# A change to a kernel

A Trainium2 kernel in Tile for eight cores. Each change is traced through the code before it is run; then its result is given, and at the end why.

## The inputs

The reference program's inputs, by name, type and shape, before any split over the cores:

~~~text
x: bfloat16 [16, 128, 32, 32]
L0_conv_w_qkv: bfloat16 [1536, 128]
L0_conv_b_qkv: bfloat16 [1536]
L0_conv_w_out: bfloat16 [128, 512]
L0_conv_b_out: bfloat16 [128]
L1_conv_w1: bfloat16 [128, 128, 3, 3]
L1_conv_w2: bfloat16 [128, 128, 3, 3]
L1_conv_gamma1: bfloat16 [128]
L1_conv_beta1: bfloat16 [128]
L1_conv_gamma2: bfloat16 [128]
L1_conv_beta2: bfloat16 [128]
~~~

## The kernel

This version passes the check below.

~~~python
import concourse.bass as bass
import concourse.tile as tile
from concourse import mybir
from concourse.masks import make_identity
F32 = mybir.dt.float32
BF = mybir.dt.bfloat16
ALU = mybir.AluOpType
AF = mybir.ActivationFunctionType
AX = mybir.AxisListType
GROUPS = [list(range(8))]
MAGIC = 12582912.0
def input_shard_spec():
    return {"x": (("core_a", "core_b", "hbm"), None, None, None)}
def kernel(tc, ins, outs):
    nc = tc.nc
    x, out = ins["x"], outs[0]
    wqkv, bqkv = ins["L0_conv_w_qkv"], ins["L0_conv_b_qkv"]
    wout, bout = ins["L0_conv_w_out"], ins["L0_conv_b_out"]
    NH, C, N, MT = 4, 128, 1024, 8
    SC = 128 ** -0.5
    with tc.sbuf_pool(name="const", bufs=1) as cp, tc.sbuf_pool(name="work", bufs=2) as wp, \
         tc.sbuf_pool(name="pp", bufs=3) as ppool:
        xb = cp.tile([128, 2, N], BF, name="xb")
        wq = cp.tile([128, 12, 128], BF, name="wq")
        wo = cp.tile([128, 512], BF, name="wo")
        bq = cp.tile([12, 128], BF, name="bq")
        wc = [cp.tile([128, 1152], BF, name=f"wc{i}") for i in range(2)]
        ident = cp.tile([128, 128], BF, name="ident")
        vec = cp.tile([128, 5], BF, name="vec")
        w_r = wqkv.rearrange("(j p) c -> p j c", p=128)
        nc.sync.dma_start(out=wq[:, 0:3], in_=w_r[:, 0:3])
        nc.scalar.dma_start(out=xb[:, 0], in_=x[0].rearrange("c h w -> c (h w)"))
        nc.sync.dma_start(out=bq[:], in_=bqkv.rearrange("(j p) -> j p", p=128))
        nc.sync.dma_start(out=wo[:], in_=wout[:, :])
        nc.sync.dma_start(out=wq[:, 3:12], in_=w_r[:, 3:12])
        nc.sync.dma_start(out=xb[:, 1], in_=x[1].rearrange("c h w -> c (h w)"))
        for i, k in enumerate(("L1_conv_w1", "L1_conv_w2")):
            nc.sync.dma_start(out=wc[i][:], in_=ins[k].rearrange("o i h w -> o (i h w)"))
        for i, k in enumerate(("L0_conv_b_out", "L1_conv_gamma1", "L1_conv_beta1", "L1_conv_gamma2", "L1_conv_beta2")):
            nc.gpsimd.dma_start(out=vec[:, i:i + 1], in_=ins[k].rearrange("(p o) -> p o", o=1))
        make_identity(nc, ident[:])
        apad = [cp.tile([128, 34, 34], BF, name=f"apad{i}") for i in range(2)]
        bpad = [cp.tile([128, 34, 34], BF, name=f"bpad{i}") for i in range(2)]
        for t in apad + bpad:
            nc.gpsimd.memset(t[:], 128.0)
        vwa = cp.tile([128, 2, MT, NH, 129], BF, name="vwa")
        nc.gpsimd.memset(vwa[:, :, :, :, 128:129], 1.0)
        x1f = cp.tile([128, 2, N], F32, name="x1f")
        x1b = cp.tile([128, 2, N], BF, name="x1b")
        with tc.psum_pool(name="ps_s", bufs=2) as pss, tc.psum_pool(name="ps_u", bufs=1) as psu, \
             tc.psum_pool(name="ps_m", bufs=1) as psm:
            A = cp.tile([128, NH, 128], BF, name="A")
            WV = cp.tile([128, NH * 128], BF, name="WV")
            woT = cp.tile([128, NH, 128], BF, name="woT")
            bT = cp.tile([128, 12], BF, name="bT")
            tb = cp.tile([128, NH], F32, name="tb")
            yc = cp.tile([128, 1], F32, name="yc")
            pm = psm.tile([128, 512], BF, name="pm_b", tag="m")
            nc.tensor.transpose(pm[:, 0:12], bq[:], ident[0:12, 0:12])
            nc.vector.tensor_copy(out=bT[:], in_=pm[:, 0:12])
            pm = psm.tile([128, 512], F32, name="pm_a", tag="m")
            for h in range(NH):
                nc.tensor.matmul(pm[:, h * 128:(h + 1) * 128], wq[:, 3 * h], wq[:, 3 * h + 1], start=True, stop=True)
            nc.vector.tensor_copy(out=A[:], in_=pm[:].rearrange("p (h c) -> p h c", h=NH))
            pm = psm.tile([128, 512], F32, name="pm_tb", tag="m")
            for h in range(NH):
                nc.tensor.matmul(pm[:, h:h + 1], wq[:, 3 * h + 1], bT[:, 3 * h:3 * h + 1], start=True, stop=True)
            nc.vector.tensor_copy(out=tb[:], in_=pm[:, 0:NH])
            pm = psm.tile([128, 512], BF, name="pm_w", tag="m")
            wov = wo[:].rearrange("o (d h) -> o d h", h=NH)
            for h in range(NH):
                nc.tensor.transpose(pm[:, h * 128:(h + 1) * 128], wov[:, :, h], ident[:])
            nc.vector.tensor_copy(out=woT[:], in_=pm[:].rearrange("p (h c) -> p h c", h=NH))
            pm = psm.tile([128, 512], F32, name="pm_wv", tag="m")
            for h in range(NH):
                nc.tensor.matmul(pm[:, h * 128:(h + 1) * 128], wq[:, 3 * h + 2], woT[:, h], start=True, stop=True)
            nc.vector.tensor_copy(out=WV[:], in_=pm[:])
            pm = psm.tile([128, 512], F32, name="pm_y", tag="m")
            for h in range(NH):
                nc.tensor.matmul(pm[:, 0:1], woT[:, h], bT[:, 3 * h + 2:3 * h + 3], start=(h == 0), stop=(h == NH - 1))
            nc.vector.tensor_tensor(out=yc[:], in0=pm[:, 0:1], in1=vec[:, 0:1], op=ALU.add)
            for b in range(2):
                for mt in range(MT):
                    pm = psm.tile([128, 512], F32, name="pm_vw", tag="m")
                    nc.tensor.matmul(pm[:], xb[:, b, mt * 128:(mt + 1) * 128], WV[:], start=True, stop=True)
                    nc.vector.tensor_copy(out=vwa[:, b, mt, :, 0:128], in_=pm[:].rearrange("p (h c) -> p h c", h=NH))
                acc = wp.tile([128, MT, 128], F32, name="acc")
                accb = wp.tile([128, MT, 128], BF, name="accb")
                for h in range(NH):
                    t = wp.tile([128, N], BF, name="t")
                    for j in range(2):
                        pm = psm.tile([128, 512], F32, name="pm_t", tag="m")
                        nc.tensor.matmul(pm[:], A[:, h], xb[:, b, j * 512:(j + 1) * 512], start=True, stop=True)
                        nc.vector.tensor_scalar(out=t[:, j * 512:(j + 1) * 512], in0=pm[:], scalar1=tb[:, h:h + 1], scalar2=None, op0=ALU.add)
                    us = [psu.tile([128, 3, 129], F32, name=f"u{g}") for g in range(3)]
                    for mt in range(MT):
                        s = pss.tile([128, N], F32, name="s")
                        for j in range(2):
                            nc.tensor.matmul(s[:, j * 512:(j + 1) * 512], xb[:, b, mt * 128:(mt + 1) * 128], t[:, j * 512:(j + 1) * 512], start=True, stop=True)
                        p = ppool.tile([128, N], BF, name="p")
                        nc.scalar.activation(out=p[:], in_=s[:], func=AF.Exp, scale=SC)
                        for nt in range(MT):
                            nc.tensor.matmul(us[nt // 3][:, nt % 3], p[:, nt * 128:(nt + 1) * 128], vwa[:, b, mt, h], start=(mt == 0 and nt % 3 == 0), stop=(mt == MT - 1), skip_group_check=True)
                    rc = wp.tile([128, MT], F32, name="rc")
                    for nt in range(MT):
                        u = us[nt // 3]
                        nc.vector.reciprocal(out=rc[:, nt:nt + 1], in_=u[:, nt % 3, 128:129])
                        if h == 0:
                            nc.vector.tensor_scalar(out=acc[:, nt], in0=u[:, nt % 3, 0:128], scalar1=rc[:, nt:nt + 1], scalar2=None, op0=ALU.mult)
                        else:
                            dst = accb if h == NH - 1 else acc
                            nc.vector.scalar_tensor_tensor(out=dst[:, nt], in0=u[:, nt % 3, 0:128], scalar=rc[:, nt:nt + 1], in1=acc[:, nt], op0=ALU.mult, op1=ALU.add)
                for j in range(2):
                    pm = psm.tile([128, 512], BF, name="pm_tr", tag="m")
                    for k in range(4):
                        nc.tensor.transpose(pm[:, k * 128:(k + 1) * 128], accb[:, j * 4 + k], ident[:])
                    nc.vector.scalar_tensor_tensor(out=x1f[:, b, j * 512:(j + 1) * 512], in0=pm[:], scalar=yc[:], in1=xb[:, b, j * 512:(j + 1) * 512], op0=ALU.add, op1=ALU.add)
                    q = wp.tile([128, 512], BF, name="q")
                    nc.vector.tensor_scalar(out=q[:], in0=x1f[:, b, j * 512:(j + 1) * 512], scalar1=15.0, scalar2=128.0, op0=ALU.mult, op1=ALU.add)
                    nc.vector.tensor_scalar(out=apad[b][:, 1 + j * 16:17 + j * 16, 1:33], in0=q[:].rearrange("p (a c) -> p a c", c=32), scalar1=128.0, scalar2=143.0, op0=ALU.max, op1=ALU.min)
                nc.gpsimd.tensor_copy(out=x1b[:, b], in_=x1f[:, b])
        wT = [cp.tile([128, 9, 128], BF, name=f"wT{i}") for i in range(2)]
        al = []
        from concourse import bass_isa
        with tc.psum_pool(name="ps_w", bufs=1) as psw, tc.psum_pool(name="ps_c", bufs=1) as psc:
            for i in range(2):
                mx = cp.tile([128, 1], F32, name=f"mx{i}")
                nc.vector.tensor_reduce(out=mx[:], in_=wc[i][:], axis=AX.X, op=ALU.max, apply_absolute_value=True)
                a_ = cp.tile([128, 1], F32, name=f"al{i}")
                nc.gpsimd.partition_all_reduce(a_[:], mx[:], 128, bass_isa.ReduceOp.max)
                nc.vector.tensor_scalar(out=a_[:], in0=a_[:], scalar1=1e-12, scalar2=None, op0=ALU.add)
                al.append(a_)
                wf = wp.tile([128, 1152], F32, name="wf")
                rb = cp.tile([128, 1], BF, name=f"rb{i}")
                rr = cp.tile([128, 5], F32, name=f"rr{i}")
                r, rh, rl, e1, e2 = (rr[:, q:q + 1] for q in range(5))
                nc.vector.reciprocal(out=r, in_=a_[:])
                nc.vector.tensor_copy(out=rb[:], in_=r)
                nc.vector.tensor_copy(out=rh, in_=rb[:])
                nc.vector.tensor_tensor(out=rl, in0=r, in1=rh, op=ALU.subtract)
                nc.vector.tensor_scalar(out=e1, in0=rh, scalar1=a_[:], scalar2=1.0, op0=ALU.mult, op1=ALU.subtract)
                nc.vector.scalar_tensor_tensor(out=e2, in0=rl, scalar=a_[:], in1=e1, op0=ALU.mult, op1=ALU.add)
                nc.vector.tensor_scalar(out=e2, in0=e2, scalar1=r, scalar2=None, op0=ALU.mult)
                nc.vector.tensor_tensor(out=rl, in0=rl, in1=e2, op=ALU.subtract)
                nc.vector.tensor_scalar(out=wf[:], in0=wc[i][:], scalar1=rl, scalar2=None, op0=ALU.mult)
                nc.vector.scalar_tensor_tensor(out=wf[:], in0=wc[i][:], scalar=rh, in1=wf[:], op0=ALU.mult, op1=ALU.add)
                nc.vector.tensor_scalar(out=wf[:], in0=wf[:], scalar1=1.0, scalar2=-1.0, op0=ALU.min, op1=ALU.max)
                wqt = wp.tile([128, 9, 128], BF, name="wqt")
                nc.vector.tensor_scalar(out=wf[:], in0=wf[:], scalar1=7.0, scalar2=MAGIC, op0=ALU.mult, op1=ALU.add)
                nc.vector.tensor_scalar(out=wqt[:], in0=wf[:].rearrange("p (c t) -> p t c", t=9), scalar1=MAGIC, scalar2=None, op0=ALU.subtract)
                pw = psw.tile([128, 9, 128], BF, name="pw")
                for k in range(9):
                    nc.tensor.transpose(pw[:, k], wqt[:, k], ident[:])
                nc.vector.tensor_copy(out=wT[i][:], in_=pw[:])
            def conv(src, w, nm):
                st = cp.tile([128, 4, 6], F32, name=f"st_{nm}")
                accs = []
                for b in range(2):
                    for j in range(2):
                        ps = psc.tile([128, 512], F32, name=f"c{b}{j}")
                        for k in range(9):
                            dy, dx = divmod(k, 3)
                            nc.tensor.matmul(ps[:], w[:, k], src[b][:, j * 16 + dy:j * 16 + dy + 16, dx:dx + 32], start=(k == 0), stop=(k == 8))
                        nc.vector.bn_stats(out=st[:, 2 * b + j], in_=ps[:])
                        accs.append(ps)
                ag = cp.tile([128, 8, 24], F32, name=f"ag_{nm}")
                with tc.collective(replica_groups=GROUPS, shared_outs=[ag[:]], sems=1) as cc:
                    (recv,) = cc.sems
                    cc.remote_dma_broadcast_einops(ag[:], st[:].rearrange("p a b -> p (a b)"), remote_sem=recv, repeat="R p f -> S p R f")
                    cc.wait_inc(recv, 16, acquire=[ag[:]])
                mv = cp.tile([128, 2], F32, name=f"mv_{nm}")
                nc.vector.bn_aggr(out=mv[:], in_=ag[:].rearrange("p a b -> p (a b)"))
                return accs, mv
            def affine(mv, i, mul, add, nm):
                gm, bt = vec[:, 1 + 2 * i:2 + 2 * i], vec[:, 2 + 2 * i:3 + 2 * i]
                s = cp.tile([128, 8], F32, name=f"aff_{nm}")
                sc, sc2, r, k, b2 = (s[:, q:q + 1] for q in range(5))
                nc.vector.tensor_scalar(out=sc, in0=al[i][:], scalar1=1.0 / 105.0, scalar2=None, op0=ALU.mult)
                nc.vector.tensor_tensor(out=sc2, in0=sc, in1=sc, op=ALU.mult)
                nc.vector.tensor_scalar(out=b2, in0=bt, scalar1=mul, scalar2=add, op0=ALU.mult, op1=ALU.add)
                nc.vector.scalar_tensor_tensor(out=sc, in0=sc, scalar=mul, in1=gm, op0=ALU.mult, op1=ALU.mult)
                nc.vector.tensor_scalar(out=r, in0=mv[:, 1:2], scalar1=sc2, scalar2=1e-5, op0=ALU.mult, op1=ALU.add)
                nc.scalar.activation(out=r, in_=r, func=AF.Sqrt)
                nc.vector.reciprocal(out=r, in_=r)
                nc.vector.tensor_tensor(out=r, in0=r, in1=sc, op=ALU.mult)
                nc.vector.scalar_tensor_tensor(out=k, in0=mv[:, 0:1], scalar=r, in1=b2, op0=ALU.mult, op1=ALU.subtract)
                nc.vector.tensor_scalar(out=k, in0=k, scalar1=-1.0, scalar2=None, op0=ALU.mult)
                return r, k
            accs, mv = conv(apad, wT[0], "1")
            r, k = affine(mv, 0, 15.0, 128.0, "1")
            for b in range(2):
                for j in range(2):
                    q = wp.tile([128, 512], BF, name="q")
                    nc.scalar.activation(out=q[:], in_=accs[2 * b + j][:], func=AF.Identity, scale=r, bias=k)
                    nc.vector.tensor_scalar(out=bpad[b][:, 1 + j * 16:17 + j * 16, 1:33], in0=q[:].rearrange("p (a c) -> p a c", c=32), scalar1=128.0, scalar2=143.0, op0=ALU.max, op1=ALU.min)
            accs, mv = conv(bpad, wT[1], "2")
            r, k = affine(mv, 1, 1.0, 0.0, "2")
            fin = cp.tile([128, 2, N], BF, name="fin")
            for b in range(2):
                for j in range(2):
                    tmp = wp.tile([128, 512], F32, name="tmp")
                    nc.scalar.activation(out=tmp[:], in_=accs[2 * b + j][:], func=AF.Identity, scale=r, bias=k)
                    nc.vector.tensor_tensor(out=fin[:, b, j * 512:(j + 1) * 512], in0=tmp[:], in1=x1f[:, b, j * 512:(j + 1) * 512], op=ALU.add)
            ev = cp.tile([128, 8, 2 * N], BF, name="ev")
            with tc.collective(replica_groups=GROUPS, shared_outs=[ev[:]], sems=1) as cc:
                (recv,) = cc.sems
                cc.remote_dma_broadcast_einops(ev[:], fin[:].rearrange("p a b -> p (a b)"), remote_sem=recv, repeat="R p f -> S p R f")
                cc.wait_inc(recv, 16, acquire=[ev[:]])
            for g in range(4):
                eng = nc.sync if g % 2 == 0 else nc.scalar
                eng.dma_start(out=out[g * 4:(g + 1) * 4].rearrange("b c h w -> c b (h w)"), in_=ev[:, g * 2:(g + 1) * 2].rearrange("p r (b f) -> p (r b) f", b=2))
~~~

## The check

Each version is built for the chip and then run in the instruction-level simulator with its race detector on. The run must end, and the outputs must be finite and agree with the reference within bounds. A version can fail by a data race, a semaphore race, a deadlock, NaN or inf, wrong values, a read of memory that it has not written, or a refusal by the build. The simulator fills memory that was never written with NaN and refuses most reads of bytes that still belong to an earlier tile. Tile gives a tile its slot at its first write; tiles of one tag take their slots in the order in which the code first writes them, while other ready work may be reordered; a deadlock over slots is found when the kernel is built. The race detector takes semaphore waits and drains, with what follows from them, as order. Queue order serves between TensorE's matmuls and transposes, except in the row-tile case below; on another engine it does not order a compute instruction's write after an earlier compute instruction's read, whatever the distance. It also counts as data races, when nothing orders them, two engines on one PSUM bank and 32-partition quadrant, reads included; two matmuls from different row tiles of one tiling mode into one bank and quadrant; and two Pool instructions in which different Q7 cores both read or both write the same 16 partitions, the cores being counted from each operand's start partition. A wait on an engine's compute instruction covers its earlier compute instructions. Most reads of SBUF or PSUM bytes last written under another tensor's name are refused, padding included.

## Change 1, to the kernel above

~~~diff
--- before.py
+++ after.py
@@ -7,205 +7,336 @@
 ALU = mybir.AluOpType
 AF = mybir.ActivationFunctionType
 AX = mybir.AxisListType
+ET = mybir.EngineType
 GROUPS = [list(range(8))]
 MAGIC = 12582912.0
+NH, C, N, MT = 4, 128, 1024, 8
+SC = 128 ** -0.5
+NG = [(0, 3), (3, 3), (6, 2)]
+DEPTH = 3
 def input_shard_spec():
     return {"x": (("core_a", "core_b", "hbm"), None, None, None)}
 def kernel(tc, ins, outs):
     nc = tc.nc
+    with tc.sbuf_pool(name="const", bufs=1) as cp, tc.sbuf_pool(name="work", bufs=2) as wp, \
+         tc.sbuf_pool(name="pp", bufs=6) as ppool, tc.psum_pool(name="ps_s", bufs=4) as pss, \
+         tc.psum_pool(name="ps_u", bufs=2) as psu, tc.psum_pool(name="ps_m", bufs=2) as psm:
+        every = [cp.tile([128, 8, 2 * N], BF, name=n) for n in ("x1all", "rawall")]
+        ags = [cp.tile([128, 8, 3], F32, name=f"ag{i}") for i in range(2)]
+        with tc.collective(replica_groups=GROUPS, shared_outs=[t[:] for t in every + ags], sems=8) as cc:
+            with tc.manual_schedule(engines={ET.PE, ET.Activation, ET.DVE, ET.SP}):
+                _body(tc, nc, ins, outs, cp, wp, ppool, pss, psu, psm, every, ags, cc)
+def _body(tc, nc, ins, outs, cp, wp, ppool, pss, psu, psm, every, ags, cc):
     x, out = ins["x"], outs[0]
-    wqkv, bqkv = ins["L0_conv_w_qkv"], ins["L0_conv_b_qkv"]
-    wout, bout = ins["L0_conv_w_out"], ins["L0_conv_b_out"]
-    NH, C, N, MT = 4, 128, 1024, 8
-    SC = 128 ** -0.5
-    with tc.sbuf_pool(name="const", bufs=1) as cp, tc.sbuf_pool(name="work", bufs=2) as wp, \
-         tc.sbuf_pool(name="pp", bufs=3) as ppool:
-        xb = cp.tile([128, 2, N], BF, name="xb")
-        wq = cp.tile([128, 12, 128], BF, name="wq")
-        wo = cp.tile([128, 512], BF, name="wo")
-        bq = cp.tile([12, 128], BF, name="bq")
-        wc = [cp.tile([128, 1152], BF, name=f"wc{i}") for i in range(2)]
-        ident = cp.tile([128, 128], BF, name="ident")
-        vec = cp.tile([128, 5], BF, name="vec")
-        w_r = wqkv.rearrange("(j p) c -> p j c", p=128)
-        nc.sync.dma_start(out=wq[:, 0:3], in_=w_r[:, 0:3])
-        nc.scalar.dma_start(out=xb[:, 0], in_=x[0].rearrange("c h w -> c (h w)"))
-        nc.sync.dma_start(out=bq[:], in_=bqkv.rearrange("(j p) -> j p", p=128))
-        nc.sync.dma_start(out=wo[:], in_=wout[:, :])
-        nc.sync.dma_start(out=wq[:, 3:12], in_=w_r[:, 3:12])
-        nc.sync.dma_start(out=xb[:, 1], in_=x[1].rearrange("c h w -> c (h w)"))
-        for i, k in enumerate(("L1_conv_w1", "L1_conv_w2")):
-            nc.sync.dma_start(out=wc[i][:], in_=ins[k].rearrange("o i h w -> o (i h w)"))
-        for i, k in enumerate(("L0_conv_b_out", "L1_conv_gamma1", "L1_conv_beta1", "L1_conv_gamma2", "L1_conv_beta2")):
-            nc.gpsimd.dma_start(out=vec[:, i:i + 1], in_=ins[k].rearrange("(p o) -> p o", o=1))
-        make_identity(nc, ident[:])
-        apad = [cp.tile([128, 34, 34], BF, name=f"apad{i}") for i in range(2)]
-        bpad = [cp.tile([128, 34, 34], BF, name=f"bpad{i}") for i in range(2)]
-        for t in apad + bpad:
-            nc.gpsimd.memset(t[:], 128.0)
-        vwa = cp.tile([128, 2, MT, NH, 129], BF, name="vwa")
-        nc.gpsimd.memset(vwa[:, :, :, :, 128:129], 1.0)
-        x1f = cp.tile([128, 2, N], F32, name="x1f")
-        x1b = cp.tile([128, 2, N], BF, name="x1b")
-        with tc.psum_pool(name="ps_s", bufs=2) as pss, tc.psum_pool(name="ps_u", bufs=1) as psu, \
-             tc.psum_pool(name="ps_m", bufs=1) as psm:
-            A = cp.tile([128, NH, 128], BF, name="A")
-            WV = cp.tile([128, NH * 128], BF, name="WV")
-            woT = cp.tile([128, NH, 128], BF, name="woT")
-            bT = cp.tile([128, 12], BF, name="bT")
-            tb = cp.tile([128, NH], F32, name="tb")
-            yc = cp.tile([128, 1], F32, name="yc")
-            pm = psm.tile([128, 512], BF, name="pm_b", tag="m")
-            nc.tensor.transpose(pm[:, 0:12], bq[:], ident[0:12, 0:12])
-            nc.vector.tensor_copy(out=bT[:], in_=pm[:, 0:12])
-            pm = psm.tile([128, 512], F32, name="pm_a", tag="m")
-            for h in range(NH):
-                nc.tensor.matmul(pm[:, h * 128:(h + 1) * 128], wq[:, 3 * h], wq[:, 3 * h + 1], start=True, stop=True)
-            nc.vector.tensor_copy(out=A[:], in_=pm[:].rearrange("p (h c) -> p h c", h=NH))
-            pm = psm.tile([128, 512], F32, name="pm_tb", tag="m")
-            for h in range(NH):
-                nc.tensor.matmul(pm[:, h:h + 1], wq[:, 3 * h + 1], bT[:, 3 * h:3 * h + 1], start=True, stop=True)
-            nc.vector.tensor_copy(out=tb[:], in_=pm[:, 0:NH])
-            pm = psm.tile([128, 512], BF, name="pm_w", tag="m")
-            wov = wo[:].rearrange("o (d h) -> o d h", h=NH)
-            for h in range(NH):
-                nc.tensor.transpose(pm[:, h * 128:(h + 1) * 128], wov[:, :, h], ident[:])
-            nc.vector.tensor_copy(out=woT[:], in_=pm[:].rearrange("p (h c) -> p h c", h=NH))
-            pm = psm.tile([128, 512], F32, name="pm_wv", tag="m")
-            for h in range(NH):
-                nc.tensor.matmul(pm[:, h * 128:(h + 1) * 128], wq[:, 3 * h + 2], woT[:, h], start=True, stop=True)
-            nc.vector.tensor_copy(out=WV[:], in_=pm[:])
-            pm = psm.tile([128, 512], F32, name="pm_y", tag="m")
-            for h in range(NH):
-                nc.tensor.matmul(pm[:, 0:1], woT[:, h], bT[:, 3 * h + 2:3 * h + 3], start=(h == 0), stop=(h == NH - 1))
-            nc.vector.tensor_tensor(out=yc[:], in0=pm[:, 0:1], in1=vec[:, 0:1], op=ALU.add)
-            for b in range(2):
-                for mt in range(MT):
-                    pm = psm.tile([128, 512], F32, name="pm_vw", tag="m")
-                    nc.tensor.matmul(pm[:], xb[:, b, mt * 128:(mt + 1) * 128], WV[:], start=True, stop=True)
-                    nc.vector.tensor_copy(out=vwa[:, b, mt, :, 0:128], in_=pm[:].rearrange("p (h c) -> p h c", h=NH))
-                acc = wp.tile([128, MT, 128], F32, name="acc")
-                accb = wp.tile([128, MT, 128], BF, name="accb")
-                for h in range(NH):
-                    t = wp.tile([128, N], BF, name="t")
-                    for j in range(2):
-                        pm = psm.tile([128, 512], F32, name="pm_t", tag="m")
-                        nc.tensor.matmul(pm[:], A[:, h], xb[:, b, j * 512:(j + 1) * 512], start=True, stop=True)
-                        nc.vector.tensor_scalar(out=t[:, j * 512:(j + 1) * 512], in0=pm[:], scalar1=tb[:, h:h + 1], scalar2=None, op0=ALU.add)
-                    us = [psu.tile([128, 3, 129], F32, name=f"u{g}") for g in range(3)]
-                    for mt in range(MT):
-                        s = pss.tile([128, N], F32, name="s")
-                        for j in range(2):
-                            nc.tensor.matmul(s[:, j * 512:(j + 1) * 512], xb[:, b, mt * 128:(mt + 1) * 128], t[:, j * 512:(j + 1) * 512], start=True, stop=True)
-                        p = ppool.tile([128, N], BF, name="p")
-                        nc.scalar.activation(out=p[:], in_=s[:], func=AF.Exp, scale=SC)
-                        for nt in range(MT):
-                            nc.tensor.matmul(us[nt // 3][:, nt % 3], p[:, nt * 128:(nt + 1) * 128], vwa[:, b, mt, h], start=(mt == 0 and nt % 3 == 0), stop=(mt == MT - 1), skip_group_check=True)
-                    rc = wp.tile([128, MT], F32, name="rc")
-                    for nt in range(MT):
-                        u = us[nt // 3]
-                        nc.vector.reciprocal(out=rc[:, nt:nt + 1], in_=u[:, nt % 3, 128:129])
-                        if h == 0:
-                            nc.vector.tensor_scalar(out=acc[:, nt], in0=u[:, nt % 3, 0:128], scalar1=rc[:, nt:nt + 1], scalar2=None, op0=ALU.mult)
-                        else:
-                            dst = accb if h == NH - 1 else acc
-                            nc.vector.scalar_tensor_tensor(out=dst[:, nt], in0=u[:, nt % 3, 0:128], scalar=rc[:, nt:nt + 1], in1=acc[:, nt], op0=ALU.mult, op1=ALU.add)
-                for j in range(2):
-                    pm = psm.tile([128, 512], BF, name="pm_tr", tag="m")
-                    for k in range(4):
-                        nc.tensor.transpose(pm[:, k * 128:(k + 1) * 128], accb[:, j * 4 + k], ident[:])
-                    nc.vector.scalar_tensor_tensor(out=x1f[:, b, j * 512:(j + 1) * 512], in0=pm[:], scalar=yc[:], in1=xb[:, b, j * 512:(j + 1) * 512], op0=ALU.add, op1=ALU.add)
-                    q = wp.tile([128, 512], BF, name="q")
-                    nc.vector.tensor_scalar(out=q[:], in0=x1f[:, b, j * 512:(j + 1) * 512], scalar1=15.0, scalar2=128.0, op0=ALU.mult, op1=ALU.add)
-                    nc.vector.tensor_scalar(out=apad[b][:, 1 + j * 16:17 + j * 16, 1:33], in0=q[:].rearrange("p (a c) -> p a c", c=32), scalar1=128.0, scalar2=143.0, op0=ALU.max, op1=ALU.min)
-                nc.gpsimd.tensor_copy(out=x1b[:, b], in_=x1f[:, b])
-        wT = [cp.tile([128, 9, 128], BF, name=f"wT{i}") for i in range(2)]
-        al = []
-        from concourse import bass_isa
-        with tc.psum_pool(name="ps_w", bufs=1) as psw, tc.psum_pool(name="ps_c", bufs=1) as psc:
-            for i in range(2):
-                mx = cp.tile([128, 1], F32, name=f"mx{i}")
-                nc.vector.tensor_reduce(out=mx[:], in_=wc[i][:], axis=AX.X, op=ALU.max, apply_absolute_value=True)
-                a_ = cp.tile([128, 1], F32, name=f"al{i}")
-                nc.gpsimd.partition_all_reduce(a_[:], mx[:], 128, bass_isa.ReduceOp.max)
-                nc.vector.tensor_scalar(out=a_[:], in0=a_[:], scalar1=1e-12, scalar2=None, op0=ALU.add)
-                al.append(a_)
-                wf = wp.tile([128, 1152], F32, name="wf")
-                rb = cp.tile([128, 1], BF, name=f"rb{i}")
-                rr = cp.tile([128, 5], F32, name=f"rr{i}")
-                r, rh, rl, e1, e2 = (rr[:, q:q + 1] for q in range(5))
-                nc.vector.reciprocal(out=r, in_=a_[:])
-                nc.vector.tensor_copy(out=rb[:], in_=r)
-                nc.vector.tensor_copy(out=rh, in_=rb[:])
-                nc.vector.tensor_tensor(out=rl, in0=r, in1=rh, op=ALU.subtract)
-                nc.vector.tensor_scalar(out=e1, in0=rh, scalar1=a_[:], scalar2=1.0, op0=ALU.mult, op1=ALU.subtract)
-                nc.vector.scalar_tensor_tensor(out=e2, in0=rl, scalar=a_[:], in1=e1, op0=ALU.mult, op1=ALU.add)
-                nc.vector.tensor_scalar(out=e2, in0=e2, scalar1=r, scalar2=None, op0=ALU.mult)
-                nc.vector.tensor_tensor(out=rl, in0=rl, in1=e2, op=ALU.subtract)
-                nc.vector.tensor_scalar(out=wf[:], in0=wc[i][:], scalar1=rl, scalar2=None, op0=ALU.mult)
-                nc.vector.scalar_tensor_tensor(out=wf[:], in0=wc[i][:], scalar=rh, in1=wf[:], op0=ALU.mult, op1=ALU.add)
-                nc.vector.tensor_scalar(out=wf[:], in0=wf[:], scalar1=1.0, scalar2=-1.0, op0=ALU.min, op1=ALU.max)
-                wqt = wp.tile([128, 9, 128], BF, name="wqt")
-                nc.vector.tensor_scalar(out=wf[:], in0=wf[:], scalar1=7.0, scalar2=MAGIC, op0=ALU.mult, op1=ALU.add)
-                nc.vector.tensor_scalar(out=wqt[:], in0=wf[:].rearrange("p (c t) -> p t c", t=9), scalar1=MAGIC, scalar2=None, op0=ALU.subtract)
-                pw = psw.tile([128, 9, 128], BF, name="pw")
-                for k in range(9):
-                    nc.tensor.transpose(pw[:, k], wqt[:, k], ident[:])
-                nc.vector.tensor_copy(out=wT[i][:], in_=pw[:])
-            def conv(src, w, nm):
-                st = cp.tile([128, 4, 6], F32, name=f"st_{nm}")
-                accs = []
-                for b in range(2):
-                    for j in range(2):
-                        ps = psc.tile([128, 512], F32, name=f"c{b}{j}")
-                        for k in range(9):
-                            dy, dx = divmod(k, 3)
-                            nc.tensor.matmul(ps[:], w[:, k], src[b][:, j * 16 + dy:j * 16 + dy + 16, dx:dx + 32], start=(k == 0), stop=(k == 8))
-                        nc.vector.bn_stats(out=st[:, 2 * b + j], in_=ps[:])
-                        accs.append(ps)
-                ag = cp.tile([128, 8, 24], F32, name=f"ag_{nm}")
-                with tc.collective(replica_groups=GROUPS, shared_outs=[ag[:]], sems=1) as cc:
-                    (recv,) = cc.sems
-                    cc.remote_dma_broadcast_einops(ag[:], st[:].rearrange("p a b -> p (a b)"), remote_sem=recv, repeat="R p f -> S p R f")
-                    cc.wait_inc(recv, 16, acquire=[ag[:]])
-                mv = cp.tile([128, 2], F32, name=f"mv_{nm}")
-                nc.vector.bn_aggr(out=mv[:], in_=ag[:].rearrange("p a b -> p (a b)"))
-                return accs, mv
-            def affine(mv, i, mul, add, nm):
-                gm, bt = vec[:, 1 + 2 * i:2 + 2 * i], vec[:, 2 + 2 * i:3 + 2 * i]
-                s = cp.tile([128, 8], F32, name=f"aff_{nm}")
-                sc, sc2, r, k, b2 = (s[:, q:q + 1] for q in range(5))
-                nc.vector.tensor_scalar(out=sc, in0=al[i][:], scalar1=1.0 / 105.0, scalar2=None, op0=ALU.mult)
-                nc.vector.tensor_tensor(out=sc2, in0=sc, in1=sc, op=ALU.mult)
-                nc.vector.tensor_scalar(out=b2, in0=bt, scalar1=mul, scalar2=add, op0=ALU.mult, op1=ALU.add)
-                nc.vector.scalar_tensor_tensor(out=sc, in0=sc, scalar=mul, in1=gm, op0=ALU.mult, op1=ALU.mult)
-                nc.vector.tensor_scalar(out=r, in0=mv[:, 1:2], scalar1=sc2, scalar2=1e-5, op0=ALU.mult, op1=ALU.add)
-                nc.scalar.activation(out=r, in_=r, func=AF.Sqrt)
-                nc.vector.reciprocal(out=r, in_=r)
-                nc.vector.tensor_tensor(out=r, in0=r, in1=sc, op=ALU.mult)
-                nc.vector.scalar_tensor_tensor(out=k, in0=mv[:, 0:1], scalar=r, in1=b2, op0=ALU.mult, op1=ALU.subtract)
-                nc.vector.tensor_scalar(out=k, in0=k, scalar1=-1.0, scalar2=None, op0=ALU.mult)
-                return r, k
-            accs, mv = conv(apad, wT[0], "1")
-            r, k = affine(mv, 0, 15.0, 128.0, "1")
-            for b in range(2):
-                for j in range(2):
-                    q = wp.tile([128, 512], BF, name="q")
-                    nc.scalar.activation(out=q[:], in_=accs[2 * b + j][:], func=AF.Identity, scale=r, bias=k)
-                    nc.vector.tensor_scalar(out=bpad[b][:, 1 + j * 16:17 + j * 16, 1:33], in0=q[:].rearrange("p (a c) -> p a c", c=32), scalar1=128.0, scalar2=143.0, op0=ALU.max, op1=ALU.min)
-            accs, mv = conv(bpad, wT[1], "2")
-            r, k = affine(mv, 1, 1.0, 0.0, "2")
-            fin = cp.tile([128, 2, N], BF, name="fin")
-            for b in range(2):
-                for j in range(2):
-                    tmp = wp.tile([128, 512], F32, name="tmp")
-                    nc.scalar.activation(out=tmp[:], in_=accs[2 * b + j][:], func=AF.Identity, scale=r, bias=k)
-                    nc.vector.tensor_tensor(out=fin[:, b, j * 512:(j + 1) * 512], in0=tmp[:], in1=x1f[:, b, j * 512:(j + 1) * 512], op=ALU.add)
-            ev = cp.tile([128, 8, 2 * N], BF, name="ev")
-            with tc.collective(replica_groups=GROUPS, shared_outs=[ev[:]], sems=1) as cc:
-                (recv,) = cc.sems
-                cc.remote_dma_broadcast_einops(ev[:], fin[:].rearrange("p a b -> p (a b)"), remote_sem=recv, repeat="R p f -> S p R f")
-                cc.wait_inc(recv, 16, acquire=[ev[:]])
-            for g in range(4):
-                eng = nc.sync if g % 2 == 0 else nc.scalar
-                eng.dma_start(out=out[g * 4:(g + 1) * 4].rearrange("b c h w -> c b (h w)"), in_=ev[:, g * 2:(g + 1) * 2].rearrange("p r (b f) -> p (r b) f", b=2))
+    x1all, rawall = every
+    V, S, P, T = nc.vector, nc.scalar, nc.gpsimd, nc.tensor
+    xb = cp.tile([128, 2, N], BF, name="xb")
+    wq = cp.tile([128, 12, 128], BF, name="wq")
+    wo = cp.tile([128, 512], BF, name="wo")
+    bq = cp.tile([12, 128], BF, name="bq")
+    wc = [cp.tile([128, 1152], BF, name=f"wc{i}") for i in range(2)]
+    ident = cp.tile([128, 128], BF, name="ident")
+    vec = cp.tile([128, 5], BF, name="vec")
+    make_identity(nc, ident[:])
+    w_r = ins["L0_conv_w_qkv"].rearrange("(j p) c -> p j c", p=128)
+    xr = x.rearrange("b c h w -> b c (h w)")
+    nc.sync.dma_start(out=wq[:, 0:3], in_=w_r[:, 0:3])
+    S.dma_start(out=xb[:, 0, 0:512], in_=xr[0][:, 0:512])
+    nc.sync.dma_start(out=bq[:], in_=ins["L0_conv_b_qkv"].rearrange("(j p) -> j p", p=128))
+    S.dma_start(out=xb[:, 0, 512:1024], in_=xr[0][:, 512:1024])
+    nc.sync.dma_start(out=wo[:], in_=ins["L0_conv_w_out"][:, :])
+    nc.sync.dma_start(out=wq[:, 3:12], in_=w_r[:, 3:12])
+    nc.sync.dma_start(out=xb[:, 1], in_=xr[1])
+    for i, k in enumerate(("L1_conv_w1", "L1_conv_w2")):
+        nc.sync.dma_start(out=wc[i][:], in_=ins[k].rearrange("o i h w -> o (i h w)"))
+    for i, k in enumerate(("L0_conv_b_out", "L1_conv_gamma1", "L1_conv_beta1", "L1_conv_gamma2", "L1_conv_beta2")):
+        nc.sync.dma_start(out=vec[:, i:i + 1], in_=ins[k].rearrange("(p o) -> p o", o=1))
+    vwa = cp.tile([128, 2, NH, MT, 129], BF, name="vwa")
+    P.memset(vwa[:, :, :, :, 128:129], 1.0)
+    apad = [cp.tile([128, 34, 34], BF, name=f"apad{i}") for i in range(2)]
+    bpad = [cp.tile([128, 34, 34], BF, name=f"bpad{i}") for i in range(2)]
+    for t_ in apad + bpad:
+        P.memset(t_[:], 128.0)
+    ones1 = cp.tile([1, 128], BF, name="ones1")
+    P.memset(ones1[:], 1.0)
+    st3 = [cp.tile([128, 3], F32, name=f"st3_{i}") for i in range(2)]
+    epst = cp.tile([128, 1], F32, name="epst")
+    c128 = cp.tile([128, 1], F32, name="c128")
+    P.memset(st3[0][:], 1.0)
+    P.memset(st3[1][:], 1.0)
+    P.memset(epst[:], 1e-5)
+    P.memset(c128[:], 128.0)
+    x1f = cp.tile([128, 2, N], F32, name="x1f")
+    x1b = cp.tile([128, 2, N], BF, name="x1b")
+    raw = cp.tile([128, 2, N], BF, name="raw")
+    A = cp.tile([128, NH, 128], BF, name="A")
+    WV = cp.tile([128, NH, 128], BF, name="WV")
+    woT = cp.tile([128, NH, 128], BF, name="woT")
+    bT = cp.tile([128, 12], BF, name="bT")
+    tb = cp.tile([128, NH], F32, name="tb")
+    yc = cp.tile([128, 1], F32, name="yc")
+    tall = cp.tile([128, 2, NH, N], BF, name="tall")
+    wov = wo[:].rearrange("o (d h) -> o d h", h=NH)
+    def pm_tile(dt=F32):
+        return psm.tile([128, 512], dt, name="pm", tag="m", padded_shape=None) if False else psm.tile([128, 512], dt, name="pm" + ("b" if dt == BF else "f"), tag="m")
+    def w_A(hs):
+        pm = pm_tile()
+        for i, h in enumerate(hs):
+            T.matmul(pm[:, i * 128:(i + 1) * 128], wq[:, 3 * h], wq[:, 3 * h + 1], start=True, stop=True)
+        V.tensor_copy(out=A[:, hs[0]:hs[-1] + 1], in_=pm[:, 0:128 * len(hs)].rearrange("p (h c) -> p h c", c=128))
+    def w_b():
+        pm = pm_tile(BF)
+        T.transpose(pm[:, 0:12], bq[:], ident[0:12, 0:12])
+        V.tensor_copy(out=bT[:], in_=pm[:, 0:12])
+    def w_tb(hs):
+        pm = pm_tile()
+        for h in hs:
+            T.matmul(pm[:, h:h + 1], wq[:, 3 * h + 1], bT[:, 3 * h:3 * h + 1], start=True, stop=True)
+        V.tensor_copy(out=tb[:, hs[0]:hs[-1] + 1], in_=pm[:, hs[0]:hs[-1] + 1])
+    def w_woT():
+        pm = pm_tile(BF)
+        for h in range(NH):
+            T.transpose(pm[:, h * 128:(h + 1) * 128], wov[:, :, h], ident[:])
+        V.tensor_copy(out=woT[:], in_=pm[:].rearrange("p (h c) -> p h c", h=NH))
+    def w_WV(hs):
+        pm = pm_tile()
+        for i, h in enumerate(hs):
+            T.matmul(pm[:, i * 128:(i + 1) * 128], wq[:, 3 * h + 2], woT[:, h], start=True, stop=True)
+        V.tensor_copy(out=WV[:, hs[0]:hs[-1] + 1], in_=pm[:, 0:128 * len(hs)].rearrange("p (h c) -> p h c", c=128))
+    def w_yc():
+        pm = pm_tile()
+        for h in range(NH):
+            T.matmul(pm[:, 0:1], woT[:, h], bT[:, 3 * h + 2:3 * h + 3], start=(h == 0), stop=(h == NH - 1))
+        V.tensor_tensor(out=yc[:], in0=pm[:, 0:1], in1=vec[:, 0:1], op=ALU.add)
+    def p_t(b, h, j):
+        pm = pm_tile()
+        sl = slice(j * 512, (j + 1) * 512)
+        T.matmul(pm[:], A[:, h], xb[:, b, sl], start=True, stop=True)
+        V.tensor_scalar(out=tall[:, b, h, sl], in0=pm[:], scalar1=tb[:, h:h + 1], scalar2=None, op0=ALU.add)
+    def p_vw(b, h, q):
+        pm = pm_tile()
+        for k in range(4):
+            mt = q * 4 + k
+            T.matmul(pm[:, k * 128:(k + 1) * 128], xb[:, b, mt * 128:(mt + 1) * 128], WV[:, h], start=True, stop=True)
+        V.tensor_copy(out=vwa[:, b, h, q * 4:q * 4 + 4, 0:128], in_=pm[:].rearrange("p (m c) -> p m c", c=128))
+    wT = [cp.tile([128, 9, 128], BF, name=f"wT{i}") for i in range(2)]
+    al = cp.tile([128, 2], F32, name="al")
+    offn = cp.tile([128, 1], F32, name="offn")
+    wf = [wp.tile([128, 1152], F32, name=f"wf{i}") for i in range(2)]
+    wqt = [wp.tile([128, 9, 128], BF, name=f"wqt{i}") for i in range(2)]
+    rr = [cp.tile([128, 5], F32, name=f"rr{i}") for i in range(2)]
+    def c_max():
+        mx = cp.tile([128, 2], BF, name="mx")
+        for i in range(2):
+            V.tensor_reduce(out=mx[:, i:i + 1], in_=wc[i][:], axis=AX.X, op=ALU.max, apply_absolute_value=True)
+        pm = pm_tile(BF)
+        for i in range(2):
+            T.transpose(pm[0:1, i * 128:(i + 1) * 128], mx[:, i:i + 1], ident[:])
+        am = cp.tile([1, 2], BF, name="am")
+        V.tensor_reduce(out=am[:], in_=pm[0:1, 0:256].rearrange("p (a b) -> p a b", a=2), axis=AX.X, op=ALU.max)
+        pm = pm_tile()
+        T.matmul(pm[:, 0:2], ones1[:], am[:], start=True, stop=True)
+        V.tensor_scalar(out=al[:], in0=pm[:, 0:2], scalar1=1e-12, scalar2=None, op0=ALU.add)
+    def c_q1(i):
+        a_ = al[:, i:i + 1]
+        rb = cp.tile([128, 1], BF, name=f"rb{i}")
+        r, rh, rl, e1, e2 = (rr[i][:, q:q + 1] for q in range(5))
+        V.reciprocal(out=r, in_=a_)
+        V.tensor_copy(out=rb[:], in_=r)
+        V.tensor_copy(out=rh, in_=rb[:])
+        V.tensor_tensor(out=rl, in0=r, in1=rh, op=ALU.subtract)
+        V.tensor_scalar(out=e1, in0=rh, scalar1=a_, scalar2=1.0, op0=ALU.mult, op1=ALU.subtract)
+        V.scalar_tensor_tensor(out=e2, in0=rl, scalar=a_, in1=e1, op0=ALU.mult, op1=ALU.add)
+        V.tensor_scalar(out=e2, in0=e2, scalar1=r, scalar2=None, op0=ALU.mult)
+        V.tensor_tensor(out=rl, in0=rl, in1=e2, op=ALU.subtract)
+    def c_q2(i):
+        V.tensor_scalar(out=wf[i][:], in0=wc[i][:], scalar1=rr[i][:, 2:3], scalar2=None, op0=ALU.mult)
+    def c_q3(i):
+        V.scalar_tensor_tensor(out=wf[i][:], in0=wc[i][:], scalar=rr[i][:, 1:2], in1=wf[i][:], op0=ALU.mult, op1=ALU.add)
+    def c_q4(i):
+        V.tensor_scalar(out=wf[i][:], in0=wf[i][:], scalar1=1.0, scalar2=-1.0, op0=ALU.min, op1=ALU.max)
+        V.tensor_scalar(out=wf[i][:], in0=wf[i][:], scalar1=7.0, scalar2=MAGIC, op0=ALU.mult, op1=ALU.add)
+    def c_q5(i):
+        V.tensor_scalar(out=wqt[i][:], in0=wf[i][:].rearrange("p (c t) -> p t c", t=9), scalar1=MAGIC, scalar2=None, op0=ALU.subtract)
+    def c_tr(i, ks):
+        pm = pm_tile(BF)
+        for n_, k in enumerate(ks):
+            T.transpose(pm[:, n_ * 128:(n_ + 1) * 128], wqt[i][:, k], ident[:])
+        V.tensor_copy(out=wT[i][:, ks[0]:ks[-1] + 1], in_=pm[:, 0:128 * len(ks)].rearrange("p (k c) -> p k c", c=128))
+    G = [cp.tile([128, 1], F32, name=f"G{i}") for i in range(2)]
+    sc2 = [cp.tile([128, 1], F32, name=f"sc2_{i}") for i in range(2)]
+    b2 = [cp.tile([128, 1], F32, name=f"b2_{i}") for i in range(2)]
+    def c_vec():
+        V.tensor_reduce(out=offn[:], in_=wqt[1][:], axis=AX.XY, op=ALU.add)
+        V.tensor_scalar(out=offn[:], in0=offn[:], scalar1=-128.0, scalar2=None, op0=ALU.mult)
+        for i, (mul, add) in enumerate(((15.0, 128.0), (1.0, 0.0))):
+            gm, bt = vec[:, 1 + 2 * i:2 + 2 * i], vec[:, 2 + 2 * i:3 + 2 * i]
+            s_ = cp.tile([128, 1], F32, name=f"s_{i}")
+            V.tensor_scalar(out=s_[:], in0=al[:, i:i + 1], scalar1=1.0 / 105.0, scalar2=None, op0=ALU.mult)
+            V.tensor_tensor(out=sc2[i][:], in0=s_[:], in1=s_[:], op=ALU.mult)
+            V.tensor_scalar(out=b2[i][:], in0=bt, scalar1=mul, scalar2=add, op0=ALU.mult, op1=ALU.add)
+            V.scalar_tensor_tensor(out=G[i][:], in0=s_[:], scalar=mul, in1=gm, op0=ALU.mult, op1=ALU.mult)
+    units = [(b, g, h) for b in range(2) for g in range(3) for h in range(NH)]
+    accs, us, ps = {}, {}, {}
+    def s_step(i):
+        (b, g, h), mt = units[i // MT], i % MT
+        n0, gn = NG[g]
+        w = gn * 128
+        s = pss.tile([128, 512], F32, name="s")
+        T.matmul(s[:, 0:w], xb[:, b, mt * 128:(mt + 1) * 128], tall[:, b, h, n0 * 128:n0 * 128 + w], start=True, stop=True)
+        p = ppool.tile([128, 384], BF, name="p")
+        S.activation(out=p[:, 0:w], in_=s[:, 0:w], func=AF.Exp, scale=SC)
+        ps[i] = p
+    def u_step(i):
+        (b, g, h), mt = units[i // MT], i % MT
+        n0, gn = NG[g]
+        if mt == 0:
+            us[i // MT] = psu.tile([128, 3, 129], F32, name="u")
+        u, p = us[i // MT], ps.pop(i)
+        for k in range(gn):
+            T.matmul(u[:, k], p[:, k * 128:(k + 1) * 128], vwa[:, b, h, mt], start=(mt == 0 and k == 0), stop=(mt == MT - 1), skip_group_check=True)
+        if mt == MT - 1:
+            drain(i // MT)
+    def drain(ui):
+        b, g, h = units[ui]
+        n0, gn = NG[g]
+        u = us.pop(ui)
+        if h == 0:
+            accs[b, g] = (wp.tile([128, 3, 128], F32, name="acc"), wp.tile([128, 3, 128], BF, name="accb"))
+        acc, accb = accs[b, g]
+        rc = wp.tile([128, 3], F32, name="rc")
+        V.reciprocal(out=rc[:, 0:gn], in_=u[:, 0:gn, 128])
+        for k in range(gn):
+            if h == 0:
+                V.tensor_scalar(out=acc[:, k], in0=u[:, k, 0:128], scalar1=rc[:, k:k + 1], scalar2=None, op0=ALU.mult)
+            else:
+                dst = accb if h == NH - 1 else acc
+                V.scalar_tensor_tensor(out=dst[:, k], in0=u[:, k, 0:128], scalar=rc[:, k:k + 1], in1=acc[:, k], op0=ALU.mult, op1=ALU.add)
+    def fin_group(b, g):
+        n0, gn = NG[g]
+        w = gn * 128
+        sl = slice(n0 * 128, n0 * 128 + w)
+        r0 = n0 * 4
+        accb = accs[b, g][1]
+        pm = pm_tile(BF)
+        for k in range(gn):
+            T.transpose(pm[:, k * 128:(k + 1) * 128], accb[:, k], ident[:])
+        V.scalar_tensor_tensor(out=x1f[:, b, sl], in0=pm[:, 0:w], scalar=yc[:], in1=xb[:, b, sl], op0=ALU.add, op1=ALU.add)
+        q = wp.tile([128, 384], BF, name="q")
+        S.activation(out=q[:, 0:w], in_=x1f[:, b, sl], func=AF.Identity, scale=15.0, bias=c128[:])
+        V.tensor_scalar(out=apad[b][:, 1 + r0:1 + r0 + 4 * gn, 1:33], in0=q[:, 0:w].rearrange("p (a c) -> p a c", c=32), scalar1=128.0, scalar2=143.0, op0=ALU.max, op1=ALU.min)
+        P.tensor_copy(out=x1b[:, b, sl], in_=x1f[:, b, sl])
+    def send(dst, src, i):
+        cc.remote_dma_broadcast_einops(dst, src, remote_sem=cc.sems[i], repeat="R p f -> S p R f")
+    w_b()
+    w_A([0])
+    w_tb([0])
+    p_t(0, 0, 0)
+    w_woT()
+    w_WV([0])
+    fill = {}
+    def at(u, *fs):
+        fill.setdefault(u, []).extend(fs)
+    at(0, lambda: p_vw(0, 0, 0), lambda: p_vw(0, 0, 1), lambda: p_t(0, 0, 1), lambda: w_A([1, 2, 3]), lambda: w_tb([1, 2, 3]), lambda: p_t(0, 1, 0), lambda: w_WV([1, 2, 3]),
+       lambda: p_vw(0, 1, 0))
+    at(1, lambda: p_vw(0, 1, 1), lambda: p_t(0, 1, 1), w_yc, lambda: p_t(0, 2, 0), lambda: p_vw(0, 2, 0), lambda: p_vw(0, 2, 1), lambda: p_t(0, 2, 1))
+    at(2, lambda: p_t(0, 3, 0), lambda: p_vw(0, 3, 0), lambda: p_vw(0, 3, 1), lambda: p_t(0, 3, 1))
+    at(4, c_max)
+    at(5, lambda: c_q1(0), lambda: c_q1(1))
+    at(6, lambda: c_q2(0), lambda: c_q3(0), lambda: c_q4(0))
+    at(7, lambda: c_q5(0), lambda: c_q2(1), lambda: c_q3(1))
+    for h in range(NH):
+        at(8 + h, *[(lambda h=h, j=j: p_t(1, h, j)) for j in range(2)], *[(lambda h=h, j=j: p_vw(1, h, j)) for j in range(2)])
+    at(13, lambda: c_q4(1), lambda: c_q5(1))
+    at(14, lambda: c_tr(0, [0, 1, 2, 3]), lambda: c_tr(0, [4, 5, 6, 7]), lambda: c_tr(0, [8]))
+    at(15, lambda: c_tr(1, [0, 1, 2, 3]), lambda: c_tr(1, [4, 5, 6, 7]), lambda: c_tr(1, [8]))
+    at(17, c_vec)
+    for b in range(2):
+        for g in range(3):
+            if (b, g) != (1, 2):
+                at(b * 12 + g * 4 + 4, lambda b=b, g=g: fin_group(b, g))
+    at(13, lambda: send(x1all[:, :, 0:N], x1b[:, 0], 0))
+    total = len(units) * MT
+    for i in range(total + DEPTH):
+        if i < total:
+            s_step(i)
+        fs = fill.get(i // MT, [])
+        if fs and not (i % MT == 0 and i >= MT):
+            fs.pop(0)()
+        if i >= DEPTH:
+            u_step(i - DEPTH)
+    assert not any(fill.values())
+    CH = [(0, 0, 16), (0, 16, 16), (1, 0, 16), (1, 16, 8), (1, 24, 8)]
+    def conv_chunk(src, w, ps_, b, r0, nr, st):
+        o0 = (r0 % 16) * 32
+        for k in range(9):
+            dy, dx = divmod(k, 3)
+            T.matmul(ps_[:, o0:o0 + nr * 32], w[:, k], src[b][:, r0 + dy:r0 + dy + nr, dx:dx + 32], start=(k == 0), stop=(k == 8), skip_group_check=True)
+        V.bn_stats(out=st, in_=ps_[:, o0:o0 + nr * 32])
+    def stats(st, i, sem):
+        V.bn_aggr(out=st3[i][:, 1:3], in_=st[:].rearrange("p a b -> p (a b)"))
+        send(ags[i][:], st3[i][:], sem)
+        cc.wait_inc(cc.sems[sem], 16, acquire=[ags[i][:]])
+        mv = cp.tile([128, 2], F32, name=f"mv{i}")
+        sd = cp.tile([128, 3], F32, name=f"sd{i}")
+        V.bn_aggr(out=mv[:], in_=ags[i][:].rearrange("p a b -> p (a b)"))
+        S.activation(out=sd[:, 0:1], in_=mv[:, 1:2], func=AF.Sqrt, scale=sc2[i][:], bias=epst[:])
+        V.reciprocal(out=sd[:, 0:1], in_=sd[:, 0:1])
+        r, nk = sd[:, 1:2], sd[:, 2:3]
+        V.tensor_scalar(out=r, in0=sd[:, 0:1], scalar1=G[i][:], scalar2=None, op0=ALU.mult)
+        return mv, r, nk
+    c1 = []
+    st = cp.tile([128, 5, 6], F32, name="stc1")
+    for n_, (b, r0, nr) in enumerate(CH):
+        if r0 % 16 == 0:
+            c1.append(pss.tile([128, 512], F32, name="s"))
+        conv_chunk(apad, wT[0], c1[-1], b, r0, nr, st[:, n_])
+        if n_ == 0:
+            fin_group(1, 2)
+            warm = cp.tile([128, 1], F32, name="warm")
+            S.activation(out=warm[:], in_=epst[:], func=AF.Sqrt)
+    mv, r, nk = stats(st, 0, 1)
+    kk = cp.tile([128, 1], F32, name="kk")
+    V.scalar_tensor_tensor(out=nk, in0=mv[:, 0:1], scalar=r, in1=b2[0][:], op0=ALU.mult, op1=ALU.subtract)
+    V.tensor_scalar(out=kk[:], in0=nk, scalar1=-1.0, scalar2=None, op0=ALU.mult)
+    for n_ in range(4):
+        b, r0 = n_ // 2, (n_ % 2) * 16
+        q = wp.tile([128, 512], BF, name="q2")
+        if n_ % 2 == 0:
+            V.tensor_scalar(out=q[:], in0=c1[n_][:], scalar1=r, scalar2=nk, op0=ALU.mult, op1=ALU.subtract)
+        else:
+            S.activation(out=q[:], in_=c1[n_][:], func=AF.Identity, scale=r, bias=kk[:])
+        V.tensor_scalar(out=bpad[b][:, 1 + r0:17 + r0, 1:33], in0=q[:].rearrange("p (a c) -> p a c", c=32), scalar1=128.0, scalar2=143.0, op0=ALU.max, op1=ALU.min)
+    send(x1all[:, :, N:2 * N], x1b[:, 1], 2)
+    c2 = []
+    st = cp.tile([128, 5, 6], F32, name="stc2")
+    for n_, (b, r0, nr) in enumerate(CH):
+        if r0 % 16 == 0:
+            c2.append(psm.tile([128, 512], F32, name="pmf", tag="m") if b == 0 else psu.tile([128, 512], F32, name="uc", tag="u"))
+        conv_chunk(bpad, wT[1], c2[-1], b, r0, nr, st[:, n_])
+        o0 = r0 * 32
+        S.activation(out=raw[:, b, o0:o0 + nr * 32], in_=c2[-1][:, (r0 % 16) * 32:(r0 % 16 + nr) * 32], func=AF.Identity, bias=offn[:])
+        if n_ == 1:
+            send(rawall[:, :, 0:N], raw[:, 0], 3)
+    mv, r, nk = stats(st, 1, 4)
+    send(rawall[:, :, N:2 * N], raw[:, 1], 5)
+    k2 = cp.tile([128, 2], F32, name="k2")
+    V.tensor_scalar(out=k2[:, 0:1], in0=mv[:, 0:1], scalar1=offn[:], scalar2=r, op0=ALU.add, op1=ALU.mult)
+    V.tensor_tensor(out=k2[:, 1:2], in0=b2[1][:], in1=k2[:, 0:1], op=ALU.subtract)
+    k = k2[:, 1:2]
+    cc.wait_inc(cc.sems[0], 16, acquire=[x1all[:, :, 0:N]])
+    cc.wait_inc(cc.sems[2], 16, acquire=[x1all[:, :, N:2 * N]])
+    cc.wait_inc(cc.sems[3], 16, acquire=[rawall[:, :, 0:N]])
+    cc.wait_inc(cc.sems[5], 16, acquire=[rawall[:, :, N:2 * N]])
+    outr = out.rearrange("(r b) c h w -> b r c (h w)", b=2)
+    for b in range(2):
+        for rk in range(8):
+            sl = slice(b * N, (b + 1) * N)
+            tmp = wp.tile([128, N], BF, name="tmp")
+            fo = ppool.tile([128, N], BF, name="fo")
+            if rk % 4 == 0:
+                V.tensor_scalar(out=tmp[:], in0=rawall[:, rk, sl], scalar1=r, scalar2=k, op0=ALU.mult, op1=ALU.add)
+            else:
+                S.activation(out=tmp[:], in_=rawall[:, rk, sl], func=AF.Identity, scale=r, bias=k)
+            V.tensor_tensor(out=fo[:], in0=tmp[:], in1=x1all[:, rk, sl], op=ALU.add)
+            nc.sync.dma_start(out=outr[b, rk], in_=fo[:])
~~~

### Trace

1. The hunks, in order.
 - Constants move to module level. `NG = [(0, 3), (3, 3), (6, 2)]` and `DEPTH = 3` are new.
 - Pools: `ps_s` 4, `ps_u` 2, `ps_m` 2 buffers; `pp` 6. One collective with eight semaphores wraps everything, under `manual_schedule` for PE, ACT, DVE and SP.
 - Loads: `xb[:, 0]` splits in two, `vec` moves to SP; new tiles are `st3`, `epst`, `c128`, `ones1`, `raw`, `tall`.
 - Weight work is cut into closures (`w_*`, `p_*`, `c_*`), whose PSUM tiles share tag `m`. The maximum goes through a transpose and a `ones1` matmul.
 - Attention is cut into 24 units of 8 steps (`s_step`, `u_step`, `drain`, `fin_group`), with `acc`/`accb` per `(b, g)`.
 - The `fill` table gives work to units; the main loop pops one entry per step.
 - Convolutions run in five chunks; statistics are sent as three numbers per core; `x1b` and `raw` are broadcast; every core forms all outputs.

2. PSUM space. Tag `s` is [128, 512] F32, 2 KiB, four banks. Tag `u` is 3·129·4 = 1548 bytes, later 2048, one bank each, two. Tag `m` takes two. The total is 8 banks of 8, so it fits.

3. SBUF space, bytes per partition.
 - `every` 65536 and `ags` 192: 65728.
 - `xb` 4096, `wq` 3072, `wo` 1024, `bq` 256, `wc` 4608, `ident` 256, `vec` 32: 79072.
 - `vwa` 16512, pads 4·2336, `ones1` 256 and four small tiles 128: 105312.
 - `x1f`, `x1b`, `raw` 16384; `A`, `WV`, `woT` 3072; three small 96; `tall` 16384; `wT` 4608; `al` and `offn` 64: 145920.
 - `wf` 2 tags × 2 × 4608 = 18432 and `wqt` 9216: 173568.
 - Small constants about 450; `acc` 3072, `accb` 1536, `rc` 64, `q` 1536, `q2` 2048, `tmp` 4096; `p` 4608, `fo` 12288: about 203300.
 - The late `stc1`, `stc2`, `mv`, `sd` and others add about 500. The Trainium skill's SBUF page gives about 208 KiB usable, 212992 bytes. It fits by some 9 KB.

4. First trips of the loop. Before it, `p_t(0, 0, 0)` writes `tall[:, 0, 0, 0:512]`; `s_step(0)` reads columns 0:384, which are covered. At i = 0 the pop is `p_vw(0, 0, 0)`, at i = 1 `p_vw(0, 0, 1)`. `u_step(0)` at i = 3 reads `vwa[:, 0, 0, 0]`, written at i = 0; column 128 comes from the memset. Unit 0 has eight entries for eight pops (the skip needs `i >= MT`).
 Unit 1: `p_t(0, 1, 0)` is popped at i = 5, before `s_step(8)`; `p_vw(0, 1, 0)` at i = 7, before `u_step(8)` at i = 11. Unit 2: `p_t(0, 2, 0)` at i = 12, before i = 16. Unit 3: `p_t(0, 3, 0)` at i = 17, before i = 24. These close.

5. Accumulation in `u`. `start=(mt == 0 and k == 0)` clears the bank's bits once; the later k of mt 0 find clear bits and overwrite, as the Trainium skill's PSUM page states. All eight mt of a unit run before the next unit touches its own tile. It closes.

6. `drain` and `fin_group`. Does each `fin_group(b, g)` come after the drain that writes `accb`? `accb` is written only at the last head:
 `dst = accb if h == NH - 1 else acc`.
 For (0, 0) that is unit 3, called from `u_step` when `mt == MT - 1`, index 3·8 + 7 = 31. `u_step(i - DEPTH)` reaches 31 at i = 34.
 The fill entry is at `b * 12 + g * 4 + 4` = 4. `at(4, c_max)` ran earlier, so the list is [c_max, fin_group(0, 0)]. At i = 32 the skip `i % MT == 0 and i >= MT` applies. At i = 33 `c_max` pops. At i = 34 `fin_group(0, 0)` pops.

7. Order within i = 34. The body is `s_step(i)`, then `fs.pop(0)()`, then `u_step(i - DEPTH)`. So `fin_group(0, 0)` is issued before `u_step(31)` and therefore before `drain(3)`. Its `T.transpose(pm[:, k * 128:(k + 1) * 128], accb[:, k], ident[:])` reads `accb`.
 Does another line fill that tile earlier? `accs[0, 0]` is made in `drain(0)` at i = 10, so the lookup succeeds; `drain(0)`, `drain(1)` and `drain(2)` write only `acc`. No memset touches it. In program order the read precedes the tile's first write; Tile tracks dependencies in the order of the code, so no edge can make the transpose wait for a later write. The tile does not even have a slot at that read.

8. Are the other groups the same?
 - (0, 1), unit 8: four `p_t`/`p_vw` entries pop at i = 65 to 68, `fin_group` at 69; unit 7's last step 63 drains at i = 66. Correct.
 - (0, 2), unit 12: the only entry, popped at i = 97; step 95 drains at i = 98. Too early.
 - (1, 0), unit 16: popped at 129, drain at 130. Too early.
 - (1, 1), unit 20: popped at 161, drain at 162. Too early.
 - (1, 2): called after the loop and one conv chunk, when all drains are done. Correct.
 Four of six groups read `accb` before its write.

9. Remaining places, briefly. `c_tr(0, ...)` in unit 14 follows `c_q5(0)` in unit 7; `c_tr(1, ...)` in 15 follows `c_q5(1)` in 13; `c_vec` in 17 follows both. `yc` is written in unit 1. The send of `x1b[:, 0]` at 13 follows `fin_group(0, 2)` in code order. Semaphores 0 to 5 each have one send and one wait of 16. `c1` uses the four `s` slots; `c2` takes two `m` and two `u`, all free by then. The two half-chunks of (1, 16) share a bank, but the first group is complete when the second starts. No earlier fault appears here.

10. Weighing. The fault of steps 6 to 8 is fixed by the Python order of the loop and so holds on every schedule. Its first instance is the transpose of `accb[:, 0]` at i = 34, of a tile that nothing has written. Whether the builder objects to the missing slot or the simulator to the bytes is not shown by the printed lines; a stall over the slot or NaN are the less likely forms. The forecast is a read of memory that was never written.

Verdict before the run: it reads memory that it has not written, or goes out of bounds (chance of passing: 3 in 100).

### Result

The version produced NaN or inf.

~~~text
concourse.bass_interp.WorkerFailure: Worker process crashed during simulation: 1 (exit code 1), 2 (exit code 1), 3 (exit code 1), 4 (exit code 1), 5 (exit code 1), 6 (exit code 1), 7 (exit code 1), 8 (exit code 1)
Worker 1 raised bass_rust.NonfiniteError: pmb_569 has 49152 nan elements, 100%
(The other workers' errors are in this exception's `raised`, and on stderr.)
~~~

## Trying a fix

Steps 6 to 8 found this fault. Worker 1's `pmb_569` has 49152 NaN elements, 128 · 384, the full width of a three-block `fin_group`: its transposes took an unwritten `accb`. Deferring all pops from unit 4 on until after the drain covers all four early groups.

~~~diff
--- before.py
+++ after.py
@@ -262,5 +262,5 @@
             s_step(i)
         fs = fill.get(i // MT, [])
-        if fs and not (i % MT == 0 and i >= MT):
+        if fs and not (i % MT == 0 and i >= MT) and not (i % MT < DEPTH and i >= 4 * MT):
             fs.pop(0)()
         if i >= DEPTH:
~~~

The previous unit drains at `i % MT == 2`; from unit 4 on, pops now begin at 3, so each `fin_group` follows its drain. Five pops remain per unit: unit 8 has five entries, the others at most three, so the assertion holds. Units 0 and 1 keep their eight and seven pops. All `tall` and `vwa` writes still precede their readers. No space is added; a hidden fault in the later broadcasts or statistics is the main risk. Chance of passing: 77 in 100.

The patched version passed the check.

The run confirms the new order in the simulator; the patched version was not run on a chip. It cures the fault: each early `fin_group` is now issued after its drain. The forecast says of entries "the others at most three"; units 9, 10 and 11 have four each, still within five pops. Given up are the first filler places of each unit from 4 on, for unrelated work too. A call next to `drain(i // MT)` would spare that work.

## Why change 1 failed

The deciding rule is Tile's: it takes dependencies from the accesses in the order in which the code issues them, so a read issued ahead of its producer gets no dependency on it. Before the change, the transposes of `accb` stood after the whole loop over the heads in the same pass over `b`, so the write always came first.

A chip would be harmed too, though not run: by the code, `x1f` would be formed from leftover bytes instead of the attention sum, and would enter `apad` and the output.

The trace in hindsight. The cause was reached, but its form was misjudged. Steps 6 and 7 decided it. Step 10 is false where it calls "a stall over the slot or NaN" "the less likely forms": the run reported NaN. That step also admitted that the printed lines do not show the builder's reaction, so its ranking was a guess. The result settles that doubt: the kernel built, and the failure came as NaN rather than as a refused read, although step 7 held that the tile "does not even have a slot at that read". Recounted, step 8 holds. The pass of the patched version, which moves only the pops, bears out the order as the fault.

To carry over. When work is hung on a pipelined loop by list position, compute for each entry the trip at which it pops and the trip at which its delayed producer is issued, including the order of calls within one trip.
